# A change to a kernel

A Trainium2 kernel in raw Bass. Each change is traced through the code before it is run; then its result is given, and at the end why.

## The inputs

From the reference program:

~~~python
kernel_name = 'mk_metaformer_d2_conv_nhwc128_r4_4540d4'
~~~

The reference program's inputs, by name, type and shape:

~~~text
x: float32 [16, 24, 24, 32]
L0_conv_Wf: float32 [32, 68]
L0_conv_bf: float32 [68]
L0_conv_k0: float32 [3, 3, 1, 32]
L0_conv_k1: float32 [5, 5, 1, 32]
L0_conv_k2: float32 [7, 7, 1, 32]
L0_conv_Wh: float32 [32, 32]
L0_conv_bh: float32 [32]
L0_conv_gamma: float32 [32]
L0_conv_beta: float32 [32]
L0_conv_Wp: float32 [32, 32]
L0_conv_bp: float32 [32]
L0_ffn_W: float32 [32, 32]
L0_ffn_V: float32 [32, 32]
L0_ffn_gamma: float32 [32]
L0_ffn_beta: float32 [32]
L1_conv_in_w: float32 [128, 32]
L1_conv_conv_w: float32 [64, 4]
L1_conv_conv_b: float32 [64]
L1_conv_x_w: float32 [34, 64]
L1_conv_dt_w: float32 [64, 2]
L1_conv_dt_b: float32 [64]
L1_conv_A_log: float32 [64, 16]
L1_conv_D: float32 [64]
L1_conv_out_w: float32 [32, 64]
L1_ffn_router_w: float32 [32, 8]
L1_ffn_router_b: float32 [8]
L1_ffn_expert_w: float32 [8, 32, 32]
L1_ffn_expert_b: float32 [8, 32]
~~~

## The kernel

This version passes the check below. Parts that the changes do not touch are left out, as marked.

~~~python
import numpy as np
import concourse.bass as bass
from concourse import mybir
from contextlib import ExitStack
B, H, W, C = 16, 24, 24, 32
L = H * W
HALF = L // 2
BLOCK = 144
BLOCKS = L // BLOCK
GROUPS = 4
J = B // GROUPS
N = J * L
LEVELS = 3
KS = [3, 5, 7]
TAP0 = [0, 9, 34]
TAPS = 83
PAD = 3
HP, WP = H + 2 * PAD, W + 2 * PAD
CHUNK = 12
CHUNKS = L // CHUNK
WARM = 40
SETS = 2
JS = J // SETS
GROUP = 4
DI, DS, DC = 64, 16, 4
T2 = B * L
DR = 2
NTILES = B * DS
BR = 3 * 2 * DS
EX = 8
BANK = 512
TOK = 128
TI = N // TOK
NT = GROUPS * TI
XT = BANK // 128
BANKS_XT = (TI + XT - 1) // XT
MAIN = [("ident", 128), ("cent", 128), ("msel", 44), ("gavg", 128), ("fw", 128), ("vt", 128),
# ... lines 38 to 40 left out
FRONT = [("wctx", 128), ("wq", 128), ("wg0", 128), ("wg1", 128), ("wg2", 128), ("wg3", 128),
         ("wh", 128), ("wp", 128), ("unit", C), ("taps", TAPS), ("bctx", 1), ("bq", 1), ("bg", 4), ("bh", 1),
         ("gamma", 1), ("beta", 1), ("bp", 1)]
def places(fields):
    at, out = 0, {}
    for name, width in fields:
        out[name] = slice(at, at + width)
        at += width
    return out, at
MAIN_AT, MAIN_W = places(MAIN)
FRONT_AT, FRONT_W = places(FRONT)
def build_program(nc, x_in, main_in, front_in, rows_in, experts_in, out):
    f32, bf16, i32 = mybir.dt.float32, mybir.dt.bfloat16, mybir.dt.int32
    ALU, ACT, AX = mybir.AluOpType, mybir.ActivationFunctionType, mybir.AxisListType
    ctx = ExitStack()
    with ctx:
        def sb(name, shape, dt=f32):
            return ctx.enter_context(nc.sbuf_tensor(name, shape, dt))[:, :]
        def sem(name):
            return ctx.enter_context(nc.semaphore(name))
        PM = sb("main_params", [128, MAIN_W])
        EWB = sb("experts", [128, GROUPS * EX * C])
        RSEL = sb("row_selectors", [128, BLOCKS * 128])
        IDLE = sb("idle", [128, BANK], bf16)
        STD = sb("std", [128, BLOCK])
        EBS = sb("expert_bias", [96, 2 * EX * C], bf16)
        ONB = sb("bf16_ones", [96, TOK], bf16)
        XCW = sb("conv_weights", [128, DC * DI])
        X = sb("residual", [128, N])
        XN = sb("normed", [128, N])
        RING = sb("ring", [128, 8 * L])
        EPS = sb("eps", [128, 3])
        SM = sb("small", [128, 128])
        WDT = sb("w_dt", [128, 128])
        FLAG = sb("flag", [1, 1], i32)
        SEL = sb("selectors", [BR, DS * 128], bf16)
        NEGI = sb("neg_ident", [BR, BR], bf16)
        BCD = nc.dram_tensor("bc_rows", (B, 2, 2, DS, L), f32, kind="Internal").ap()
        BIG = sb("big", [128, 4 * T2])
        PS = ctx.enter_context(nc.psum_tensor("banks", [128, 8, BANK], f32))
        pos = [0]
        def big(cols):
            v = BIG[:, pos[0]:pos[0] + cols]
            pos[0] += cols
            assert pos[0] <= 4 * T2
            return v
        PF = big(FRONT_W)
        DIAG = big(TAPS * C)
        CP = [big(J * HP * WP).rearrange("p (j h w) -> p j h w", j=J, h=HP) for _ in range(2)]
        XNT = big(N)
        QS = big(N)
        GLOBAL = big(N)
        ALLC, ALLT = big(N), big(N)
        MT = big(N)
        XO = big(N)
        WPG = big(128)
        ACC = big(N).rearrange("p (a j h w) -> p a j h w", a=2, j=J, w=W)
        pos[0] = 0
        WX = big(N)
        YP = big(J * (L + 1)).rearrange("p (j t) -> p j t", j=J)
        STARTS = big(J * (CHUNKS - 1)).rearrange("p (j c) -> p j c", j=J)
        DIFF = big(J * (CHUNKS - 1)).rearrange("p (j c) -> p j c", j=J)
        SDIAG = big(128)
        EBF = big(2 * EX * C)
        EBT = big(EX * C).bitcast(bf16)
        pos[0] = 0
        XC = big(T2)
        GZ = big(T2)
        DT = [big(L) for _ in range(3)]
        DDIAG = big(128)
        CT = [big(2 * L) for _ in range(5)]
        BT = [big(L) for _ in range(3)]
        DECAY = [big(L) for _ in range(3)]
        DTX = [big(L) for _ in range(2)]
        SPLIT = [big(L // 2).bitcast(bf16)[0:BR, :] for _ in range(4)]
        STAGE = [big(L)[64:128, :] for _ in range(3)]
        XNR = BIG[:, pos[0]:pos[0] + N]
        TMP = [big(L) for _ in range(2)]
        MORE = big(2 * L)
        pos[0] = 0
        LG, PR, S1, S2, RST, CNT = (big(NT * EX) for _ in range(6))
        MROW = big(2 * NT)
        PROD = [big(2 * EX * C) for _ in range(6)]
        YT = big(NT * C)
        assert pos[0] <= T2
        SQ = RING[:, 0:N]
        SLOT_PAIR = ([RING[:, 2 * i * L:2 * (i + 1) * L] for i in range(4)] + [MORE] +
                     [XN[:, 2 * i * L:2 * (i + 1) * L] for i in range(2)])
        PAIRS = len(SLOT_PAIR)
        SLOT = [t[:, i * L:(i + 1) * L] for t in SLOT_PAIR for i in range(2)]
        SLOTS = len(SLOT)
        AEXP, ANEG = SM[:, 0:DS], SM[:, DS:2 * DS]
        GSUM, GTOTAL, GGLOB, BPG = SM[:, 32:40], SM[:, 40:44], SM[:, 44:48], SM[:, 50:51]
        MV, MEX, MEXT = SM[:, 48:50], SM[:, 52:54], SM[:, 54:56]
        NVAR, SDEV, RSD, BSCALE, BSHIFT, BBIAS, NDIFF = (SM[:, 56 + i:57 + i] for i in range(7))
        STATS, SPARE = SM[:, 64:64 + 48], SM[:, 112:128]
        Y_PAIR = 3
        POOL_U = (3, 7, 11, 15)
        V_AFTER, BC_AFTER = 6, 10
        AHEAD, POOL_AHEAD = 2, 4
        PREPARED = 2
        def par(name):
            return PM[:, MAIN_AT[name]]
        def fpar(name):
            return PF[:, FRONT_AT[name]]
        def pair(p, rows=slice(0, 128)):
            return PS[rows, 2 * p:2 * p + 2, 0:HALF]
        def row(p):
            return PS[:, 2 * p:2 * p + 2, :].rearrange("p a c -> p (a c)")[:, 0:L]
        def img(t, j, rows=slice(0, 128)):
            return t[rows, j * L:(j + 1) * L].rearrange("p (a c) -> p a c", a=2)
        def pair_matmul(p, lhsT, rhs, at, rows=slice(0, 128), start=True, stop=True, again=False):
            for a in range(2):
                last = nc.tensor.matmul(PS[rows, 2 * p + a, 0:HALF], lhsT,
                                        rhs[:, bass.ds(at + a * HALF, HALF)], start=start, stop=stop,
                                        skip_group_check=again)
            return last
# ... lines 158 to 194 left out
        out_mm, x3_part, x3_set = sem("out_mm"), sem("x3_part"), sem("x3_set")
        lg_mm, lg_step, lg_sub, lg_exp, weights_set = (sem("lg_mm"), sem("lg_step"), sem("lg_sub"), sem("lg_exp"),
                                                       sem("weights_set"))
        halved = sem("halved")
# ... lines 199 to 201 left out
        LINEAR = [("turn", 0), ("turn", 1), ("q", 0), ("q", 1), ("global", 0), ("global", 1),
                  ("gate0", 0), ("gate0", 1), ("gate1", 0), ("gate1", 1), ("gate2", 0), ("gate2", 1)]
        LIN_ACT = [u for u in LINEAR if u[0] in ("turn", "q", "global")]
        LIN_DVE = [u for u in LINEAR if u not in LIN_ACT]
        LINEAR_AFTER = {(1, 0): {3 + 2 * i: LINEAR[i] for i in range(6)},
                        (2, 0): {4 + 7 * i: LINEAR[6 + i] for i in range(4)},
                        (2, 1): {14: LINEAR[10], 26: LINEAR[11]}}
        GATE_AFTER = {(2, 0): {2: (0, 0), 5: (0, 1), 8: (1, 0), 11: (1, 1)}, (2, 1): {7: (2, 0)}}
        SHARE = {(0, 0): range(1, 9, 3), (0, 1): range(1, 9, 3), (1, 0): range(1, 22, 2), (1, 1): range(1, 22, 2),
                 (2, 0): range(2, 47, 3), (2, 1): list(range(2, 47, 3)) + [47, 48]}
        DVE_TAPS = {half: list(taps) for half, taps in SHARE.items()}
        PE_TAPS = {(l, a): [t for t in range(KS[l] ** 2) if t not in taps] for (l, a), taps in DVE_TAPS.items()}
        def window(src, l, t, a, j, rows=slice(0, 128)):
            r0 = PAD + a * H // 2 + t // KS[l] - KS[l] // 2
            c0 = PAD + t % KS[l] - KS[l] // 2
            return src[rows, j, r0:r0 + H // 2, c0:c0 + W]
        def below(l, t):
            return t // KS[l] > KS[l] // 2
        def gelus(l, a):
            return 2 * l + a if l < 2 else 4 + GROUPS * a
        POOL_TILES = [n for n in range(NTILES) if n % DS in POOL_U]
        DVE_TILES = [n for n in range(NTILES) if n % DS not in POOL_U]
        USERS = []
# ... lines 225 to 230 left out
        def released(user):
            kind, i = user
            if kind == "tile":
                return i + 1
            return (i - PREPARED) * DS + (V_AFTER - 0.7 if kind == "v" else BC_AFTER + 2.0)
        HELD, PLACES, OWNER_AHEAD = [None] * 3, {}, {}
# ... lines 237 to 240 left out
        def place_of(user):
            return PLACES[user]
        def wait_place(engine, user):
            if OWNER_AHEAD[user] is None:
                return
            kind, i = OWNER_AHEAD[user]
            engine.wait_ge({"tile": scanned, "v": v_set, "bc": low_set}[kind], i + 1)
        def late(n):
            owner = OWNER_AHEAD["tile", n]
            return owner is not None and released(owner) > n - 1.6
        def wait_slot(engine, n):
            if n >= SLOTS:
                engine.wait_ge(y_added, n - SLOTS + 1)
        def image(t, i):
            return t[:, i * L:(i + 1) * L]
        QUADS = [("conv", 0), ("conv", 1), ("conv", 2), ("rows", 0), ("conv", 3), ("rows", 1),
                 ("conv", 4), ("conv", 5), ("conv", 6), ("conv", 7)] + [("z", u) for u in range(2 * J)]
        QUAD_OF = {user: k % 2 for k, user in enumerate(QUADS)}
        def first_chunk(k):
            return max(0, -(k // CHUNK))
        def at_step(t, k, shift=0, images=slice(0, J)):
            c0 = first_chunk(k)
            return t[:, images, CHUNK * c0 + k + shift:CHUNK * (CHUNKS - 1) + k + shift + 1:CHUNK]
        def images_of(h):
            return slice(h * JS, (h + 1) * JS)
        def group_bank(g, h):
            return PS[:, 4 + 2 * h + g % 2, 0:GROUP * JS * CHUNKS].rearrange("p (k j c) -> p k j c", k=GROUP, j=JS)
        def step_place(k, h):
            g, i = (k + WARM) // GROUP, (k + WARM) % GROUP
            return group_bank(g, h)[:, i, :, first_chunk(k):]
        def slow_bank(k):
            return PS[:, k % 2, 0:J * CHUNKS]
        REC_STEPS = list(range(-WARM, CHUNK))
        def half_of(t, a):
            return t.rearrange("p (b h w) -> p b h w", b=GROUPS, w=W)[:, :, a * H // 2:(a + 1) * H // 2, :]
        def inside(cp, a):
            return cp[:, :, PAD + a * H // 2:PAD + (a + 1) * H // 2, PAD:PAD + W]
        def quad(q):
            return PS[:, 4 * q:4 * q + 4, 0:HALF]
        def quad_rows(q):
            return quad(q).rearrange("p b (h w) -> p b h w", w=W)
        def halves(t, a):
            return t.rearrange("p (y c) -> p y c", y=J)[:, :, a * HALF:(a + 1) * HALF]
        def quad_bank(q):
            return lambda r: 4 * q + r
        def own(w):
            return lambda r: w[:, C * r:C * (r + 1)]
        def plain(t, a):
            return lambda rows, c: t[rows, c * L + a * HALF:c * L + (a + 1) * HALF]
        def strips(bank, weights, src, start, stop):
            for r in range(GROUPS):
                rows = slice(C * r, C * (r + 1))
                for c in range(GROUPS):
                    last = nc.tensor.matmul(PS[C * c:C * (c + 1), bank(r), 0:HALF], weights(r)[rows, :], src(rows, c),
                                            start=start, stop=stop)
            return last
        def keep_warm(times, cols=BANK, bank=2):
            for _ in range(times):
                nc.tensor.matmul(PS[:, bank, 0:cols], IDLE[:, 0:128], IDLE[:, 0:cols], start=True, stop=True)
# ... lines 300 to 331 left out
        def bring_table(function, i):
            nc.scalar.activation(SPARE[:, i:i + 1], EPS[:, 0:1], function)
        def ln_act(act, n, eps):
            bring_table(ACT.Sqrt, n)
            for a in range(2):
                act.wait_ge(ln_cent, 2 * n + a + 1)
                nc.scalar.activation(halves(SQ, a), quad(a), ACT.Square).then_inc(ln_sq, 1)
            act.wait_ge(ln_var, n + 1)
            nc.scalar.activation(STD, PS[:, 0, 0:BLOCK], ACT.Sqrt, bias=EPS[:, eps:eps + 1]).then_inc(ln_std, 1)
        def ln_dve(dve, n, dst, aside=None):
            for a in range(2):
                dve.wait_ge(ln_sq, 2 * n + a + 1)
                nc.vector.tensor_copy(halves(dst, a), quad(a)).then_inc(ln_copy, 1)
            if aside is not None:
                aside()
            dve.wait_ge(ln_std, n + 1)
            nc.vector.reciprocal(STD, STD).then_inc(ln_rstd, 1)
            dve.wait_ge(ln_copy, 2 * n + 2)
            for a in range(2):
                dve.wait_ge(ln_back, 2 * n + a + 1)
                nc.vector.tensor_tensor(halves(dst, a), halves(dst, a), quad(a), ALU.mult).then_inc(ln_out, 1)
        def tokens(t, i):
            return t[:, i:N:TI]
        YT4 = YT.rearrange("p (g i c) -> p g i c", g=GROUPS, i=TI)
        POOL_SUMS = list(range(1, 2 * TI, 3))
        def wait_sums(engine, u):
            on_pool = len([v for v in POOL_SUMS if v < u])
            if u > on_pool:
                engine.wait_ge(ex_sum, u - on_pool)
            if on_pool:
                engine.wait_ge(ex_sum_pool, on_pool)
        def add_experts(dve, u):
            i, h = u // 2, u % 2
            dve.wait_ge(ex_prod, u + 1)
            nc.vector.tensor_reduce(YT4[:, 2 * h:2 * h + 2, i, :],
                                    PROD[u % 6].rearrange("p (t e c) -> p t c e", t=2, e=EX),
                                    AX.X, ALU.add).then_inc(ex_sum, 1)
        def finish_tiles(dve, m):
            i0, i1 = XT * m, min(XT * (m + 1), TI)
            dve.wait_ge(xt_mm, m + 1)
            wait_sums(dve, 2 * i1)
            here = YT4[:, :, i0:i1, :].rearrange("p g i c -> p i g c")
            res = PS[:, m % 2, 0:(i1 - i0) * 128].rearrange("p (i g c) -> p i g c", g=GROUPS, c=C)
            nc.vector.tensor_tensor(here, here, res, ALU.add).then_inc(yt_set, 1)
# ... lines 376 to 384 left out
            def store_rows(b):
                sp.wait_ge(staged, b + 1)
                sp.dma_start(BCD[b].rearrange("w d s t -> (w d s) t"), STAGE[b % 3]).then_inc(rows_stored[b % 3], 16)
            def spread_rows(dst, b, w, s, count, loaded):
                for d in range(2):
                    rows = BCD[b, w, d, s:s + count].rearrange("s t -> (s t)")
                    sp.dma_start(dst[d * DI:(d + 1) * DI, :], rows.unsqueeze(0).to_broadcast([DI, count * L])).then_inc(loaded, 16)
            def load_b(n):
                m = POOL_TILES.index(n)
                if m >= 3:
                    sp.wait_ge(u_pool, m - 2)
                spread_rows(BT[m % 3], n // DS, 0, n % DS, 1, b_loaded[m % 3])
            def load_c(k):
                if k >= 5:
                    sp.wait_ge(weighted, k - 4)
                spread_rows(CT[k % 5], 2 * k // DS, 1, 2 * k % DS, 2, c_loaded[k % 5])
# ... lines 401 to 420 left out
        def _(pool):
# ... lines 422 to 437 left out
            def step_sizes(b):
                pool.wait_ge(sp_set, b + 1)
                nc.gpsimd.tensor_tensor(DT[b % 3], DT[b % 3], TMP[b % 2], ALU.add).then_inc(dt_set, 1)
                pool.wait_ge(dt_set, b + 1)
                pool.wait_ge(xc_set, 2 * (b // GROUPS + 1))
                if b >= 2:
                    pool.wait_ge(u_dve, (b - 1) * (DS - len(POOL_U)))
                    pool.wait_ge(u_pool, (b - 1) * len(POOL_U))
                nc.gpsimd.tensor_tensor(DTX[b % 2], DT[b % 3], image(XC, b), ALU.mult).then_inc(dtx_set, 1)
            def inputs_on_pool(n):
                m = POOL_TILES.index(n)
                pool.wait_ge(b_loaded[m % 3], 32 * (m // 3 + 1))
                pool.wait_ge(dtx_set, n // DS + 1)
                wait_slot(pool, n)
                nc.gpsimd.tensor_tensor(SLOT[n % SLOTS], BT[m % 3], DTX[n // DS % 2], ALU.mult).then_inc(u_pool, 1)
            def weigh(k):
                pool.wait_ge(scanned, 2 * k + 2)
                pool.wait_ge(c_loaded[k % 5], 32 * (k // 5 + 1))
                slots = SLOT_PAIR[k % PAIRS]
                nc.gpsimd.tensor_tensor(slots, slots, CT[k % 5], ALU.mult).then_inc(weighted, 1)
# ... lines 458 to 465 left out
            for k, u in enumerate(POOL_SUMS):
                i, h = u // 2, u % 2
                halves = PROD[u % 6].rearrange("p (t r) -> p t r", t=2)
                pool.wait_ge(ex_prod, u + 1)
                for n, width in enumerate((4 * C, 2 * C)):
# ... lines 471 to 484 left out
            def linear_out(u):
                kind, a = u
                act.wait_ge(lin_mm, LINEAR.index(u) + 1)
                dst = {"turn": XNT, "q": QS, "global": GLOBAL}[kind]
                bias = {"turn": 0.0, "q": fpar("bq"), "global": fpar("bg")[:, LEVELS:LEVELS + 1]}[kind]
                nc.scalar.activation(half_of(dst, a), quad_rows(1), ACT.Identity, bias=bias).then_inc(lin_act, 1)
# ... lines 491 to 535 left out
            def four(t, j, a):
                return t[:, j * N // J * GROUPS:(j + 1) * N // J * GROUPS].rearrange("p (g c) -> p g c", g=GROUPS)[:, :, a * HALF:(a + 1) * HALF]
            def step_inputs(b, p):
                act.wait_ge(v_mm, b + 1)
                if b >= 3:
                    act.wait_ge(dtx_set, b - 2)
                nc.scalar.activation(img(DT[b % 3], 0), pair(p), ACT.Identity, bias=par("dtb")).then_inc(v_set, 1)
            def stage_rows(b, p):
                act.wait_ge(bc_mm, b + 1)
                if b >= 3:
                    act.wait_ge(rows_stored[b % 3], 16 * (b // 3))
                nc.scalar.activation(img(STAGE[b % 3], 0, slice(0, 64)), pair(p, slice(64, 128)), ACT.Copy).then_inc(staged, 1)
                if b >= 4:
                    act.wait_ge(u_dve, (b - 3) * (DS - len(POOL_U)))
                nc.scalar.activation(img(SPLIT[b % 4], 0, slice(0, 96)), pair(p, slice(0, 96)), ACT.Copy).then_inc(high_set, 1)
            def middle(b, p):
                act.wait_ge(rest_mm, b + 1)
                nc.scalar.activation(img(SPLIT[b % 4], 0, slice(0, 64)), pair(p, slice(0, 64)), ACT.Copy).then_inc(middle_set, 1)
            def low(b, p):
                act.wait_ge(last_mm, b + 1)
                nc.scalar.activation(img(SPLIT[b % 4], 0, slice(0, 32)), pair(p, slice(0, 32)), ACT.Copy).then_inc(low_set, 1)
            def conv_out(u):
                act.wait_ge(conv_mm, u + 1)
                nc.scalar.activation(four(XC, u // 2, u % 2), quad(QUAD_OF[("conv", u)]), ACT.Silu, bias=par("convb")).then_inc(xc_set, 1)
            def z_out(u):
                act.wait_ge(z_mm, u + 1)
                nc.scalar.activation(four(GZ, u // 2, u % 2), quad(QUAD_OF[("z", u)]), ACT.Silu).then_inc(z_set, 1)
# ... lines 563 to 626 left out
        def _(dve):
# ... lines 628 to 663 left out
                            dve.wait_ge(gelu_set, 2 * l)
                        tap = fpar("taps")[:, TAP0[l] + t:TAP0[l] + t + 1]
                        for j in range(J):
                            if k == 0:
                                nc.vector.tensor_scalar(ACC[:, a, j], window(src, l, t, a, j), tap, None,
                                                        ALU.mult).then_inc(tap_dve, 1)
                            else:
                                dve.wait_ge(tap_dve, done - J + 1)
                                nc.vector.scalar_tensor_tensor(out=ACC[:, a, j], in0=window(src, l, t, a, j), scalar=tap,
                                                               in1=ACC[:, a, j], op0=ALU.mult, op1=ALU.add).then_inc(tap_dve, 1)
                            done += 1
                        g = GATE_AFTER.get((l, a), {}).get(k)
                        if g is not None:
                            gate(*g)
            nc.vector.tensor_scalar(WPG, fpar("wp"), fpar("gamma"), None, ALU.mult).then_inc(wpg_set, 1)
            gate(2, 1)
            dve.wait_ge(glob_set, 1)
            dve.wait_ge(lin_act, len(LIN_ACT))
            dve.wait_ge(half_added, 2 * GROUPS)
            for j in range(J):
                here = slice(j * L, (j + 1) * L)
                nc.vector.scalar_tensor_tensor(out=ALLC[:, here], in0=GLOBAL[:, here], scalar=GGLOB[:, j:j + 1],
                                               in1=ALLC[:, here], op0=ALU.mult, op1=ALU.add).then_inc(glob_added, 1)
            dve.wait_ge(mod_mm, 1)
            for a in range(2):
                nc.vector.scalar_tensor_tensor(out=halves(XO, a), in0=quad(a), scalar=fpar("bh"), in1=halves(QS, a),
                                               op0=ALU.add, op1=ALU.mult).then_inc(xo_set, 1)
            def proj_bias():
                dve.wait_ge(bp_mm, 1)
                nc.vector.tensor_tensor(BPG, PS[:, 1, 0:1], fpar("bp"), ALU.add).then_inc(bp_set, 1)
            ln_dve(dve, 1, XN, proj_bias)
            dve.wait_ge(bp_set, 1)
            for a in range(2):
                dve.wait_ge(proj_mm, a + 1)
                nc.vector.scalar_tensor_tensor(out=halves(X, a), in0=quad(a), scalar=BPG, in1=halves(X, a),
                                               op0=ALU.add, op1=ALU.add).then_inc(x1_set, 1)
            ln_dve(dve, 2, XN)
            nc.vector.memset(YP[:, :, 0:1], 0.0).then_inc(y_zero, 1)
            nc.vector.memset(at_step(YP, -WARM), 0.0).then_inc(y_zero, 1)
            for i in range(2 * J):
                dve.wait_ge(wx_mm, i // J + 1)
                nc.vector.bn_stats(STATS[:, 6 * i:6 * i + 6], PS[:, i, 0:HALF]).then_inc(stats_set, 1)
            dve.wait_ge(stats_set, 2 * J)
            steps = [0]
            def step(ins):
                steps[0] += 1
                ins.then_inc(bn_step, 1)
                dve.wait_ge(bn_step, steps[0])
            step(nc.vector.bn_aggr(MV, STATS))
            step(nc.vector.tensor_copy(MEX[:, 0:1], MV[:, 0:1]))
            step(nc.vector.scalar_tensor_tensor(out=MEX[:, 1:2], in0=MV[:, 0:1], scalar=MV[:, 0:1], in1=MV[:, 1:2],
                                                op0=ALU.mult, op1=ALU.add))
            dve.wait_ge(stats_mm, 1)
            mean = MEXT[:, 0:1]
            step(nc.vector.tensor_copy(MEXT, PS[:, 0, 0:2]))
            nc.vector.scalar_tensor_tensor(out=NVAR, in0=mean, scalar=mean, in1=MEXT[:, 1:2],
                                           op0=ALU.mult, op1=ALU.subtract).then_inc(var_set, 1)
            dve.wait_ge(sdev_set, 1)
            step(nc.vector.reciprocal(RSD, SDEV))
            step(nc.vector.tensor_tensor(BSCALE, RSD, par("fgam"), ALU.mult))
            step(nc.vector.scalar_tensor_tensor(out=BSHIFT, in0=mean, scalar=BSCALE, in1=par("fbet"),
                                                op0=ALU.mult, op1=ALU.subtract))
            def drive_group(g):
                q, r = -((GROUP * g - WARM) // CHUNK), (GROUP * g - WARM) % CHUNK
                c0 = max(0, q)
                for h in range(SETS):
                    if g >= 2:
                        dve.wait_ge(rec_y[h], GROUP * (g - 1))
                    dve.wait_ge(wx_set, 2)
                    wx = WX.rearrange("p (j c k) -> p j c k", j=J, k=CHUNK)[:, images_of(h), c0 - q:CHUNKS - q, r:r + GROUP]
                    nc.vector.tensor_scalar(group_bank(g, h)[:, :, :, c0:].rearrange("p k j c -> p j c k"), wx, BSCALE, BSHIFT,
                                            ALU.mult, ALU.subtract).then_inc(driven[h], 1)
            dve.wait_ge(banks_open, 1)
            for g in range(2):
                drive_group(g)
            nc.vector.tensor_scalar(SDIAG, par("ident"), BSCALE, None, ALU.mult).then_inc(sdiag_set, 1)
            nc.vector.tensor_scalar(BBIAS, BSHIFT, -1.0, None, ALU.mult).then_inc(sdiag_set, 1)
            nc.vector.memset(ONB, 1.0).then_inc(eb_step, 1)
            n_eb = [1]
            def estep(ins):
                n_eb[0] += 1
                ins.then_inc(eb_step, 1)
                dve.wait_ge(eb_step, n_eb[0])
            eb = par("eb")
            estep(nc.vector.tensor_copy(EBS[0:96, :], eb[0:96, :]))
            estep(nc.vector.tensor_tensor(EBF[0:96, :], eb[0:96, :], EBS[0:96, :], ALU.subtract))
            estep(nc.vector.tensor_copy(EBT[0:96, :], EBF[0:96, :]))
            estep(nc.vector.tensor_copy(EBS[32:64, :], EBF[32:64, :]))
            estep(nc.vector.tensor_tensor(EBF[0:96, :], EBF[0:96, :], EBT[0:96, :], ALU.subtract))
            nc.vector.tensor_copy(EBS[64:96, :], EBF[64:96, :]).then_inc(eb_set, 1)
            drive_group(2)
            dve.wait_ge(main_loaded, 16)
            nc.vector.tensor_tensor(XCW.rearrange("p (k d) -> p k d", k=DC), par("convw").rearrange("p (k d) -> p k d", k=DC),
                                    par("inwx").unsqueeze(1).to_broadcast([128, DC, DI]), ALU.mult).then_inc(xcw_set, 1)
            nc.vector.tensor_copy(SEL.rearrange("p (k c) -> p k c", c=DI),
                                  par("bsel")[0:BR, :].unsqueeze(2).to_broadcast([BR, 2 * DS, DI])).then_inc(sel_set, 1)
            drive_group(3)
            nc.vector.tensor_scalar(NEGI[:, :], par("ident")[0:BR, 0:BR], -1.0, None, ALU.mult).then_inc(sel_set, 1)
            nc.vector.tensor_scalar(DDIAG, par("ident"), par("dvec"), None, ALU.mult).then_inc(sel_set, 1)
            dve.wait_ge(wdt_mm, 1)
            nc.vector.tensor_copy(WDT[:, :], PS[:, 1, 0:128]).then_inc(wdt_set, 1)
            for g in range(4, len(REC_STEPS) // GROUP):
                if g == WARM // GROUP + 2:
                    for h in range(SETS):
                        dve.wait_ge(rec_y[h], WARM)
                    nc.vector.tensor_copy(STARTS, YP[:, :, CHUNK:L:CHUNK]).then_inc(starts_saved, 1)
                drive_group(g)
            dve.wait_ge(starts_saved, 1)
            for h in range(SETS):
                dve.wait_ge(rec_y[h], len(REC_STEPS))
            nc.vector.tensor_tensor(DIFF, YP[:, :, CHUNK:L:CHUNK], STARTS, ALU.not_equal).then_inc(diff_step, 1)
            dve.wait_ge(diff_step, 1)
            nc.vector.tensor_reduce(NDIFF, DIFF, AX.XY, ALU.max).then_inc(ndiff_set, 1)
            dve.wait_ge(count_mm, 1)
            nc.vector.tensor_scalar(FLAG[0:1, 0:1], PS[0:1, 0, 0:1], 1.0, None, ALU.min).then_inc(flag_set, 1)
            dve.wait_ge(rec_done, 1)
            for a in range(2):
                nc.vector.tensor_tensor(halves(X, a), halves(X, a), YP[:, :, 1 + a * HALF:1 + (a + 1) * HALF],
                                        ALU.add).then_inc(x2_set, 1)
            ln_dve(dve, 3, XN)
            dve.wait_ge(aexp_set, 1)
            nc.vector.tensor_scalar(ANEG, AEXP, -1.0, None, ALU.mult).then_inc(a_set, 1)
            def inputs_on_dve(n):
                m = DVE_TILES.index(n)
                dve.wait_ge(b_spread, m + 1)
                dve.wait_ge(dtx_set, n // DS + 1)
                u = row(place_of(("tile", n)))
                nc.vector.tensor_tensor(u, u, DTX[n // DS % 2], ALU.mult).then_inc(u_dve, 1)
            def scan(n):
                dve.wait_ge(decay_set, n + 1)
                slot, place = SLOT[n % SLOTS], row(place_of(("tile", n)))
                if n in POOL_TILES:
                    dve.wait_ge(u_pool, POOL_TILES.index(n) + 1)
                    nc.vector.tensor_tensor_scan(slot, place, slot, 0.0, ALU.mult, ALU.add).then_inc(scanned, 1)
                else:
                    m = DVE_TILES.index(n)
                    dve.wait_ge(u_dve, m + 1)
                    wait_slot(dve, n)
                    nc.vector.tensor_tensor_scan(slot, DECAY[m % 3], place, 0.0, ALU.mult, ALU.add).then_inc(scanned, 1)
            def gate_image(b):
                dve.wait_ge(y_added, DS * (b + 1))
                dve.wait_ge(z_set, 2 * (b // GROUPS + 1))
                nc.vector.tensor_tensor(img(GZ, b), img(GZ, b), pair(Y_PAIR), ALU.mult).then_inc(gated_y, 1)
            for n in range(-AHEAD, NTILES):
                if n == 10:
                    dve.wait_ge(z_mm, 2 * J)
                if n >= 0:
                    scan(n)
                for m in (n + 1, n + 2):
                    if m in DVE_TILES and m - (1 if late(m) else 2) == n:
                        inputs_on_dve(m)
                if n >= DS and n % DS == 5:
                    gate_image(n // DS - 1)
            gate_image(B - 1)
            for j in range(J):
                for d in range(2):
                    p = 2 * (j % 2) + d
                    dve.wait_ge(out_mm, 2 * j + d + 1)
                    if d == 1:
                        dve.wait_ge(x3_part, j + 1)
                    nc.vector.tensor_tensor(img(X, j), pair(p), img(X, j), ALU.add).then_inc(x3_set if d else x3_part, 1)
            ln_dve(dve, 4, XN)
            n_lg = [0]
            def lstep(ins):
                n_lg[0] += 1
                ins.then_inc(lg_step, 1)
                dve.wait_ge(lg_step, n_lg[0])
            def t3(t):
                return t.rearrange("p (n e) -> p n e", e=EX)
            def over(t):
                return t.unsqueeze(2).to_broadcast([TOK, NT, EX])
            m = MROW[:, 0:NT]
            lstep(nc.vector.memset(RST, 1.0))
            lstep(nc.vector.memset(t3(RST)[:, :, 0:1], 0.0))
            dve.wait_ge(lg_mm, 1)
            rb = par("rb").unsqueeze(1).to_broadcast([TOK, NT // 2, EX])
            for h in range(2):
                lstep(nc.vector.tensor_tensor(t3(LG)[:, h * NT // 2:(h + 1) * NT // 2, :],
                                              PS[:, h, 0:NT // 2 * EX].rearrange("p (n e) -> p n e", e=EX), rb, ALU.add))
            lstep(nc.vector.tensor_reduce(m, t3(LG), AX.X, ALU.max))
            nc.vector.tensor_tensor(t3(LG), t3(LG), over(m), ALU.subtract).then_inc(lg_sub, 1)
            dve.wait_ge(lg_exp, 1)
            lstep(nc.vector.tensor_reduce(m, t3(LG), AX.X, ALU.add))
            lstep(nc.vector.reciprocal(m, m))
            lstep(nc.vector.tensor_tensor(t3(PR), t3(LG), over(m), ALU.mult))
            def first_largest(probs, sel, best):
                lstep(nc.vector.tensor_reduce(best, t3(probs), AX.X, ALU.max))
                lstep(nc.vector.tensor_tensor(t3(sel), t3(probs), over(best), ALU.is_equal))
                lstep(nc.vector.tensor_tensor_scan(CNT, RST, sel, 0.0, ALU.mult, ALU.add))
                lstep(nc.vector.scalar_tensor_tensor(out=sel, in0=CNT, scalar=1.0, in1=sel,
                                                     op0=ALU.is_equal, op1=ALU.mult))
            first_largest(PR, S1, m)
            m2 = MROW[:, NT:2 * NT]
            lstep(nc.vector.scalar_tensor_tensor(out=LG, in0=S1, scalar=-2.0, in1=PR,
                                                 op0=ALU.mult, op1=ALU.add))
            first_largest(LG, S2, m2)
            lstep(nc.vector.tensor_tensor(S1, S1, S2, ALU.add))
            lstep(nc.vector.tensor_tensor(S1, S1, PR, ALU.mult))
            lstep(nc.vector.tensor_tensor(m, m, m2, ALU.add))
            lstep(nc.vector.reciprocal(m, m))
            nc.vector.tensor_tensor(t3(PR), t3(S1), over(m), ALU.mult).then_inc(weights_set, 1)
            dve.wait_ge(weights_set, 1)
            for u in range(2 * TI):
                i, h = u // 2, u % 2
                dve.wait_ge(ex_mm, u + 1)
                if u >= 6:
                    wait_sums(dve, u - 5)
                n = GROUPS * i + 2 * h
                wts = t3(PR)[:, n:n + 2, :].unsqueeze(3).to_broadcast([TOK, 2, EX, C])
                nc.vector.tensor_tensor(PROD[u % 6].rearrange("p (t e c) -> p t e c", t=2, e=EX),
                                        PS[:, 2 + u % 6, :].rearrange("p (t e c) -> p t e c", t=2, e=EX),
                                        wts, ALU.mult).then_inc(ex_prod, 1)
                if u >= 1 and u - 1 not in POOL_SUMS:
                    add_experts(dve, u - 1)
                if i >= 1 and i % XT == 1 and h == 1 and i > 1:
                    finish_tiles(dve, i // XT - 1)
            add_experts(dve, 2 * TI - 1)
            finish_tiles(dve, BANKS_XT - 1)
        @block.tensor
        def _(pe):
            pe.wait_ge(consts_set, 1)
            keep_warm(12)
            pe.wait_ge(first_loaded, 16)
            ln_pe(pe, 0, X, lambda a: pe.wait_ge(x_loaded[a], 16))
            pe.wait_ge(front_loaded, 16)
            pe.wait_ge(main_loaded, 16)
            for a in range(2):
                pe.wait_ge(ln_out, a + 1)
                strips(quad_bank(a), own(fpar("wctx")), plain(XN, a), True, True).then_inc(ctx_mm, 1)
            def linear(u, q):
                kind, a = u
                k = LINEAR.index(u)
                src = XN if kind in ("turn", "gate1") else XNT
                if src is XNT:
                    pe.wait_ge(lin_act, 2)
                if k >= 1:
                    before = LINEAR[k - 1]
                    if before in LIN_ACT:
                        pe.wait_ge(lin_act, LIN_ACT.index(before) + 1)
                    else:
                        pe.wait_ge(gated, GROUPS * (LIN_DVE.index(before) + 1))
                w = {"turn": par("ident"), "q": fpar("wq"), "global": fpar("wg3"), "gate0": fpar("wg0"),
                     "gate1": fpar("wg1"), "gate2": fpar("wg2")}[kind]
                strips(quad_bank(q), own(w), plain(src, a), True, True).then_inc(lin_mm, 1)
            pe.wait_ge(ctx_act, 1)
            summed = 0
            for l in range(LEVELS):
                src = CP[l % 2]
                pe.wait_ge(diag_made, l + 1)
                if l >= 1:
                    pe.wait_ge(gelu_set, 2 * l - 1)
                for a in range(2):
                    if (l, a) == (1, 1):
                        pe.wait_ge(lin_act, len(LIN_ACT))
                    if (l, a) == (2, 1):
                        pe.wait_ge(gated, 4 * GROUPS)
                    for i, t in enumerate(PE_TAPS[l, a]):
                        if a == 0 and below(l, t) and not below(l, PE_TAPS[l, a][i - 1]):
                            if l == 0:
                                pe.wait_ge(ctx_dve, 1)
                            else:
                                pe.wait_ge(gelu_set, 2 * l)
                        n = TAP0[l] + t
                        strips(quad_bank(a), lambda r: DIAG[:, n * C:(n + 1) * C],
                               lambda rows, c: window(src, l, t, a, c, rows), i == 0, False)
                        u = LINEAR_AFTER.get((l, a), {}).get(i)
                        if u is not None:
                            if u == ("gate2", 0):
                                pe.wait_ge(gelu_set, 4 + GROUPS)
                            if a == 0:
                                pe.wait_ge(gelu_set, 2 * l)
                            linear(u, 1 - a)
                    summed += J * len(DVE_TAPS[l, a])
                    pe.wait_ge(tap_dve, summed)
                    strips(quad_bank(a), own(par("ident")), lambda rows, c: ACC[rows, a, c], False, True).then_inc(tap_mm, 1)
            pe.wait_ge(gelu_set, 4 + 2 * GROUPS)
            pe.wait_ge(gated, 6 * GROUPS)
            for a in range(2):
                strips(quad_bank(a), own(fpar("wh")), plain(ALLT, a), True, False)
            for j in range(J):
                pe.wait_ge(glob_added, j + 1)
                for a in range(2):
                    last = nc.tensor.matmul(PS[:, 4 * a + j, 0:HALF], fpar("wh"),
                                            ALLC[:, j * L + a * HALF:j * L + (a + 1) * HALF], start=False, stop=True)
            last.then_inc(mod_mm, 1)
            def proj_bias():
                nc.tensor.matmul(PS[:, 1, 0:1], fpar("wp"), fpar("beta"), start=True, stop=True).then_inc(bp_mm, 1)
            ln_pe(pe, 1, XO, lambda a: pe.wait_ge(xo_set, a + 1), turn=True, aside=proj_bias)
            pe.wait_ge(wpg_set, 1)
            for a in range(2):
                pe.wait_ge(ln_out, 2 * 1 + a + 1)
                strips(quad_bank(a), own(WPG), plain(XN, a), True, True).then_inc(proj_mm, 1)
            ln_pe(pe, 2, X, lambda a: pe.wait_ge(x1_set, a + 1), turn=True)
            for a in range(2):
                pe.wait_ge(ln_out, 2 * 2 + a + 1)
                strips(quad_bank(a), own(par("fw")), plain(XN, a), True, True).then_inc(wx_mm, 1)
            pe.wait_ge(wx_set, 1)
            nc.tensor.matmul(PS[:, 1, 0:128], par("xwd")[0:4, :], par("dtw")[0:4, :], start=True, stop=True).then_inc(wdt_mm, 1)
            keep_warm(4)
            pe.wait_ge(bn_step, 3)
            nc.tensor.matmul(PS[:, 0, 0:2], par("gavg"), MEX, start=True, stop=True).then_inc(stats_mm, 1)
            pe.wait_ge(wx_set, 2)
            for bank in range(4, 4 + 2 * SETS):
                last = nc.tensor.matmul(PS[:, bank, :], IDLE[:, 0:128], IDLE, start=True, stop=True)
            last.then_inc(banks_open, 1)
            pe.wait_ge(y_zero, 2)
            keep_warm(4)
            for q, k in enumerate(REC_STEPS):
                for h in range(SETS):
                    if q % GROUP == 0:
                        pe.wait_ge(driven[h], q // GROUP + 1)
                    if q >= 1:
                        pe.wait_ge(rec_y[h], q)
                    nc.tensor.matmul(step_place(k, h), par("vt"), at_step(YP, k, 0, images_of(h)), start=False, stop=True,
                                     skip_group_check=True).then_inc(rec_mm[h], 1)
                    keep_warm(1, 128)
            pe.wait_ge(ndiff_set, 1)
            nc.tensor.matmul(PS[0:1, 0, 0:1], NDIFF, par("ones"), start=True, stop=True).then_inc(count_mm, 1)
            pe.wait_ge(flag_set, 1)
            moved = pe.value_load(FLAG[0:1, 0:1], min_val=0, max_val=1)
            with pe.If(moved == 1):
                pe.wait_ge(sdiag_set, 2)
                with pe.Fori(0, CHUNKS - 1) as p:
                    for k in range(CHUNK):
                        pe.wait_ge(slow_y, p * CHUNK + (k + 1))
                        nc.tensor.matmul(slow_bank(k), SDIAG, at_step(WX.rearrange("p (j t) -> p j t", j=J), k),
                                         start=True, stop=False)
                        nc.tensor.matmul(slow_bank(k), par("vt"), at_step(YP, k), start=False, stop=True).then_inc(slow_mm, 1)
            ln_pe(pe, 3, X, lambda a: pe.wait_ge(x2_set, a + 1))
            pe.wait_ge(ln_out, 2 * 3 + 2)
            pe.wait_ge(xcw_set, 1)
            def conv_unit(u):
                q, j, a = QUAD_OF[("conv", u)], u // 2, u % 2
                pe.wait_ge(turned, J + j + 1)
                for k in reversed(range(DC)):
                    first = max(a * HALF, DC - 1 - k)
                    rhs = slice(j * L + first - (DC - 1) + k, j * L + (a + 1) * HALF - (DC - 1) + k)
                    for d, src in enumerate((XN, XNR)):
                        for g in range(GROUPS):
                            c = slice(C * g, C * (g + 1))
                            last = nc.tensor.matmul(PS[d * DI:(d + 1) * DI, 4 * q + g, first - a * HALF:HALF],
                                                    XCW[c, k * DI:(k + 1) * DI], src[c, rhs],
                                                    start=k == DC - 1, stop=k == 0)
                last.then_inc(conv_mm, 1)
            def z_unit(u):
                q, at = QUAD_OF[("z", u)], u * HALF
                for d, src in enumerate((XN, XNR)):
                    for g in range(GROUPS):
                        c = slice(C * g, C * (g + 1))
                        last = nc.tensor.matmul(PS[d * DI:(d + 1) * DI, 4 * q + g, 0:HALF], par("inwz")[c, :],
                                                src[c, at:at + HALF], start=True, stop=True)
                last.then_inc(z_mm, 1)
            def v_rows(b, p):
                pair_matmul(p, WDT, XC, b * L).then_inc(v_mm, 1)
            def bc_rows(b, p):
                pair_matmul(p, par("bcw"), XC, b * L).then_inc(bc_mm, 1)
            def take_high(b, p):
                pe.wait_ge(high_set, b + 1)
                pair_matmul(p, NEGI[:, 0:64], SPLIT[b % 4], 0, slice(0, 64), start=False, again=True).then_inc(rest_mm, 1)
            def take_middle(b, p):
                pe.wait_ge(middle_set, b + 1)
                pair_matmul(p, NEGI[:, 0:32], SPLIT[b % 4], 0, slice(0, 32), start=False, again=True).then_inc(last_mm, 1)
            pe.wait_ge(wdt_set, 1)
            pe.wait_ge(sel_set, 3)
            for k, user in enumerate(QUADS):
                if k >= 2:
                    kind, i = QUADS[k - 2]
                    pe.wait_ge({"conv": xc_set, "z": z_set, "rows": low_set}[kind], i + 1)
                kind, i = user
                if kind == "conv":
                    conv_unit(i)
                elif kind == "z":
                    z_unit(i)
                else:
                    pe.wait_ge(xc_set, 2)
                    v_rows(i, 2 * QUAD_OF[user])
                    bc_rows(i, 2 * QUAD_OF[user] + 1)
                if k >= 1 and QUADS[k - 1][0] == "rows":
                    b = QUADS[k - 1][1]
                    take_high(b, 2 * QUAD_OF[QUADS[k - 1]] + 1)
                    take_middle(b, 2 * QUAD_OF[QUADS[k - 1]] + 1)
            pe.wait_ge(z_set, 2 * J)
            def spread_b(n):
                b, s = n // DS, n % DS
                place = place_of(("tile", n))
                wait_place(pe, ("tile", n))
                if s == 0:
                    pe.wait_ge(low_set, b + 1)
                lhsT = SEL[:, s * 128:(s + 1) * 128]
                nc.tensor.matmul(PS[:, 2 * place, :], lhsT, SPLIT[b % 4][:, 0:BANK], start=True, stop=True)
                nc.tensor.matmul(PS[:, 2 * place + 1, 0:L - BANK], lhsT, SPLIT[b % 4][:, BANK:L],
                                 start=True, stop=True).then_inc(b_spread, 1)
            def add_state(n):
                b, s = n // DS, n % DS
                if s == 0:
                    if b >= 1:
                        pe.wait_ge(gated_y, b)
                    pair_matmul(Y_PAIR, DDIAG, XC, b * L, stop=False)
                pe.wait_ge(weighted, n // 2 + 1)
                pair_matmul(Y_PAIR, par("ident"), SLOT[n % SLOTS], 0, start=False, stop=s == DS - 1).then_inc(y_added, 1)
            ADDS = [[-6],[-5],[-4],[-3],[-2],[-1],[0],[1],[2],[3],[4],[5],[6],[7],[8],[9]]
            for n in range(-AHEAD, NTILES + 6):
                m = n + AHEAD
                b = m // DS + PREPARED
                adds = [n // DS * DS + s for s in ADDS[n % DS] if n >= 0 and 0 <= n // DS * DS + s < NTILES]
                if b < B and m % DS == V_AFTER:
                    wait_place(pe, ("v", b))
                    v_rows(b, place_of(("v", b)))
                if b < B and m % DS == BC_AFTER:
                    wait_place(pe, ("bc", b))
                    bc_rows(b, place_of(("bc", b)))
                if m in DVE_TILES and not late(m):
                    spread_b(m)
                for s in adds:
                    add_state(s)
                if m in DVE_TILES and late(m):
                    spread_b(m)
                if b < B and m % DS == BC_AFTER + 1:
                    take_high(b, place_of(("bc", b)))
                if b < B and m % DS == BC_AFTER + 2:
                    take_middle(b, place_of(("bc", b)))
            for j in range(J):
                pe.wait_ge(gated_y, B if j == 1 else GROUPS * (j + 1))
                if j >= 2:
                    pe.wait_ge(x3_set, j - 1)
                for d in range(2):
                    p, r = 2 * (j % 2) + d, slice(d * DI, (d + 1) * DI)
                    for a in range(2):
                        for g in range(GROUPS):
                            y = GZ[r, (GROUPS * j + g) * L:(GROUPS * j + g + 1) * L]
                            if d == 1:
                                y = y[:, ::-1]
                            last = nc.tensor.matmul(PS[C * g:C * (g + 1), 2 * p + a, 0:HALF], par("outw")[r, :],
                                                    y[:, a * HALF:(a + 1) * HALF], start=True, stop=True)
                    last.then_inc(out_mm, 1)
            ln_pe(pe, 4, X, lambda a: pe.wait_ge(x3_set, J))
            pe.wait_ge(ln_out, 2 * 4 + 2)
            for i in range(TI):
                last = nc.tensor.matmul(PS[:, i // (TI // 2), i % (TI // 2) * GROUPS * EX:(i % (TI // 2) + 1) * GROUPS * EX],
                                        tokens(XN, i), par("rw"), start=True, stop=True)
            last.then_inc(lg_mm, 1)
            pe.wait_ge(eb_set, 1)
            pe.wait_ge(experts_loaded, 16)
            pe.wait_ge(lg_step, 4)
            for i in range(TI):
                if i % XT == 0:
                    m = i // XT
                    if m >= 2:
                        pe.wait_ge(yt_set, m - 1)
                    for k in range(i, min(i + XT, TI)):
                        last = nc.tensor.matmul(PS[:, m % 2, (k - i) * 128:(k - i + 1) * 128], tokens(X, k),
                                                par("ident"), start=True, stop=True)
                    last.then_inc(xt_mm, 1)
                for h in range(2):
                    u = 2 * i + h
                    if u >= 6:
                        pe.wait_ge(ex_prod, u - 5)
                    nc.tensor.matmul(PS[:, 2 + u % 6, :], tokens(XN, i), EWB[:, h * 2 * EX * C:(h + 1) * 2 * EX * C],
                                     start=True, stop=False)
                    nc.tensor.matmul(PS[:, 2 + u % 6, :], ONB, EBS, start=False, stop=True).then_inc(ex_mm, 1)
def lay_out(inputs):
    a = {k: np.asarray(v) for k, v in inputs.items()}
    f = np.float32
    x = np.ascontiguousarray(a["x"].reshape(GROUPS, J, L, C).transpose(0, 3, 1, 2)).reshape(128, N)
    def blocks(w, times=GROUPS):
        r, c = w.shape
        o = np.zeros((times * r, times * c), f)
        for i in range(times):
            o[i * r:(i + 1) * r, i * c:(i + 1) * c] = w
        return o
    def down(w, times=GROUPS):
        return np.tile(w.reshape(w.shape[0], -1), (times, 1))
    main, front = np.zeros((128, MAIN_W), f), np.zeros((128, FRONT_W), f)
    def put(name, w):
        where = MAIN_AT if name in MAIN_AT else FRONT_AT
        (main if name in MAIN_AT else front)[0:w.shape[0], where[name]] = w
    eye, one = np.eye(128, dtype=f), blocks(np.full((C, C), 1.0 / C, f))
    put("ident", eye)
    put("cent", eye - one)
    msel = np.zeros((GROUPS, C, 44), f)
    for g in range(GROUPS):
        msel[g, :, 12 + g] = 1.0 / C
    put("msel", msel.reshape(128, 44))
    rows = np.zeros((J, 2 * BLOCKS, GROUPS, BLOCKS, GROUPS, C), f)
    for q in range(BLOCKS):
        for g in range(GROUPS):
            rows[:, q, g, q, g, :] = 1.0
    rows = rows.reshape(128, BLOCKS * 128)
    put("gavg", np.tile(np.eye(C, dtype=f) / GROUPS, (GROUPS, GROUPS)))
    put("ones", np.ones((128, 1), f))
    wf, bf = a["L0_conv_Wf"], a["L0_conv_bf"]
    put("wq", blocks(wf[:, 0:C]))
    put("wctx", blocks(wf[:, C:2 * C]))
    for l in range(LEVELS + 1):
        put(f"wg{l}", blocks(np.tile(wf[:, 2 * C + l:2 * C + l + 1], (1, C))))
    put("bq", down(bf[0:C]))
    put("bctx", down(bf[C:2 * C]))
    put("bg", np.tile(bf[2 * C:].reshape(1, -1), (128, 1)))
    put("wh", blocks(a["L0_conv_Wh"]))
    put("wp", blocks(a["L0_conv_Wp"]))
    put("unit", np.tile(np.eye(C, dtype=f), (GROUPS, 1)))
    put("taps", np.concatenate([down(a[f"L0_conv_k{l}"].reshape(-1, C).T) for l in range(LEVELS)], 1))
    for name, key in (("bh", "bh"), ("gamma", "gamma"), ("beta", "beta"), ("bp", "bp")):
        put(name, down(a["L0_conv_" + key]))
    put("fw", blocks(a["L0_ffn_W"].T))
    put("vt", blocks(a["L0_ffn_V"].T))
    put("fgam", down(a["L0_ffn_gamma"]))
    put("fbet", down(a["L0_ffn_beta"]))
    iw, xw = a["L1_conv_in_w"], a["L1_conv_x_w"]
    put("inwx", np.tile(iw[0:DI].T, (GROUPS, 1)))
    put("inwz", np.tile(iw[DI:].T, (GROUPS, 1)))
    put("convw", np.tile(a["L1_conv_conv_w"].T.reshape(1, DC * DI), (128, 1)))
    put("xwd", blocks(xw[0:DR], 2))
    put("dtw", blocks(a["L1_conv_dt_w"].T, 2))
    bcw = np.zeros((2, DI, 4, 2, DS), f)
    for d in range(2):
        for part in range(4):
            w = 1 if part == 3 else 0
            bcw[d, :, part, d] = xw[DR + w * DS:DR + (w + 1) * DS].T
    put("bcw", bcw.reshape(128, 128))
    bsel = np.zeros((3, 2, DS, DS, 2), f)
    for d in range(2):
        for i in range(DS):
            bsel[:, d, i, i, d] = 1.0
    put("bsel", bsel.reshape(BR, 2 * DS))
    put("outw", down(a["L1_conv_out_w"].T, 2))
    put("convb", down(a["L1_conv_conv_b"], 2))
    put("dvec", down(a["L1_conv_D"], 2))
    put("dtb", down(a["L1_conv_dt_b"], 2))
    put("alog", down(a["L1_conv_A_log"], 2))
    put("rw", blocks(a["L1_ffn_router_w"]))
    put("rb", np.tile(a["L1_ffn_router_b"].reshape(1, EX), (128, 1)))
    experts = blocks(np.ascontiguousarray(a["L1_ffn_expert_w"].transpose(1, 0, 2)).reshape(C, EX * C))
    eb = np.zeros((96, 2 * EX * C), f)
    eb[0:96:32] = np.tile(a["L1_ffn_expert_b"].reshape(1, EX * C), (1, 2))
    put("eb", eb)
    return {"x_in": x, "main_in": main, "front_in": front, "rows_in": rows, "experts_in": experts}
def kernel(**inputs):
    import concourse.bacc as bacc
    from concourse.bass_utils import run_bass_kernel_spmd
    nc = bacc.Bacc("TRN2", target_bir_lowering=False, num_devices=1)
    arrays = lay_out(inputs)
    args = [nc.dram_tensor(name, a.shape, mybir.dt.float32, kind="ExternalInput").ap() for name, a in arrays.items()]
    out = nc.dram_tensor("out", (B * L, C), mybir.dt.float32, kind="ExternalOutput").ap()
    build_program(nc, *args, out)
    r = run_bass_kernel_spmd(nc, [arrays], core_ids=[0])
    return r.results[0]["out"].reshape(B, H, W, C)
~~~

## The check

Each version is built for the chip and then run in the instruction-level simulator with its race detector on. The run must end, and the outputs must be finite and agree with the reference within bounds. A version can fail by a data race, a semaphore race, a deadlock, NaN or inf, wrong values, a read of memory that it has not written, or a refusal by the build. The simulator fills memory that was never written with NaN and refuses most reads of bytes that still belong to an earlier tile. The race detector takes semaphore waits and drains, with what follows from them, as order. Queue order serves between TensorE's matmuls and transposes, except in the row-tile case below; on another engine it does not order a compute instruction's write after an earlier compute instruction's read, whatever the distance. It also counts as data races, when nothing orders them, two engines on one PSUM bank and 32-partition quadrant, reads included; two matmuls from different row tiles of one tiling mode into one bank and quadrant; and two Pool instructions in which different Q7 cores both read or both write the same 16 partitions, the cores being counted from each operand's start partition. A wait on an engine's compute instruction covers its earlier compute instructions. Most reads of SBUF or PSUM bytes last written under another tensor's name are refused, padding included.

## Change 1, to the kernel above

~~~diff
--- before.py
+++ after.py
@@ -836,6 +836,8 @@
             lstep(nc.vector.memset(RST, 1.0))
             lstep(nc.vector.memset(t3(RST)[:, :, 0:1], 0.0))
             dve.wait_ge(lg_mm, 1)
+            lstep(nc.vector.transpose(PROD[0][:,0:288], PS[:, 0, 0:288]))
+            lstep(nc.vector.transpose(PROD[1][:,0:192], PROD[0][:,0:192]))
             rb = par("rb").unsqueeze(1).to_broadcast([TOK, NT // 2, EX])
             for h in range(2):
                 lstep(nc.vector.tensor_tensor(t3(LG)[:, h * NT // 2:(h + 1) * NT // 2, :],
@@ -1104,7 +1106,7 @@
             last.then_inc(lg_mm, 1)
             pe.wait_ge(eb_set, 1)
             pe.wait_ge(experts_loaded, 16)
-            pe.wait_ge(lg_step, 4)
+            pe.wait_ge(lg_step, 6)
             for i in range(TI):
                 if i % XT == 0:
                     m = i // XT
~~~

### Trace

1. Hunk by hunk.
   - Hunk 1 adds two Vector instructions between `dve.wait_ge(lg_mm, 1)` and the `rb` line. The first is a transpose of `PS[:, 0, 0:288]` into `PROD[0][:,0:288]`. The second is a transpose of `PROD[0][:,0:192]` into `PROD[1][:,0:192]`. Both go through `lstep`, so both touch `lg_step`. The memory touched is PSUM bank 0 and two parts of `BIG`.
   - Hunk 2 raises the Tensor engine's wait on `lg_step` from 4 to 6.

2. Sizes. N = J*L = 4*576 = 2304, TI = 18, NT = 72, so NT*EX = 576 and NT//2*EX = 288. `PROD` tiles are 2*8*32 = 512 columns of fp32. Both new outputs (288 and 192 columns) fit inside their tiles, and 288 fits the 512-word bank.

3. Is every one of the 288 PSUM columns written before the transpose reads it? The logits loop writes bank `i // 9` at columns `i % 9 * 32` to `+32`. Trip i=0 writes bank 0, columns 0:32; i=8 writes bank 0, 256:288; i=9 moves to bank 1 at 0:32; i=17 ends at 288. `tokens(XN, i)` is `t[:, i:N:18]`, 128 columns, so all 128 partitions are filled. `last.then_inc(lg_mm, 1)` is on the last matmul, and the Trainium skill's TensorE page says matmuls complete in program order. The read is covered exactly.

4. Operand rules. The Vector engine may read PSUM and write SBUF, and the Trainium skill on VectorE gives its transpose as independent 32×32 blocks. 128, 288 and 192 all divide by 32: 4×9 and 4×6 blocks. Input and output shapes and dtypes agree, and all start at partition 0. The skill gives no dtype list for fp32 in this path, so a small build risk stays.

5. Does the second transpose read stale or unwritten data? `lstep` does `ins.then_inc(lg_step, 1)` and then `dve.wait_ge(lg_step, n_lg[0])`. The first transpose is therefore complete before the second starts, and columns 0:192 lie inside 0:288. The values are finite logits under the same tensor `BIG`.

6. Semaphore count, by hand: memset `RST` 1, memset of its first column 2, transposes 3 and 4, the two `rb` adds 5 and 6. The adds read banks 0 and 1. Previously they were 3 and 4, matching `wait_ge(lg_step, 4)`; now `wait_ge(lg_step, 6)` lands on the second add. After it the Tensor engine writes `PS[:, m % 2, ...]` with m=0 in bank 0, then m=1 in bank 1. Had 4 stayed, bank 0 would race with the adds; with 6 that opening is shut. Later `lstep` calls use the running counter, so their own waits shift along. The Vector engine needs nothing from the Tensor engine between values 3 and 6, so no cycle forms.

7. Could the new early writes to `PROD` strike bytes still in use? Offsets: six areas of 576 make 3456, `MROW` adds 144, so `PROD[0]` starts at 3600 and `PROD[1]` covers 4112 to 4624. These overlie `XC` images 6 to 8. Their Tensor readers (`v_rows`, `bc_rows`, the `DDIAG` matmul) precede the logits, covered by `lg_mm`. The Pool reader is `DT * XC`, incrementing `dtx_set`; `inputs_on_dve` waits on `dtx_set` up to 16 in the last image. The ACT writes of `XC` are carried by `xc_set` into those Pool and Tensor waits. Every earlier access is ordered.

8. Later accesses of the same bytes: at u=0 and u=1 the Vector engine overwrites `PROD[0]` and `PROD[1]` in full, 512 columns, after the `lstep` waits. Pool and `add_experts` read only after `ex_prod`. No transposed value survives into a result.

9. Bank 0 neighbours: `ln_act` reads bank 0 for layer norm 4 and posts `ln_std`, which `ln_dve(dve, 4, XN)` awaits earlier. The ACT softmax lines are left out; their printed partners are `lg_sub` and `lg_exp`, which sit after the adds and keep their values. No other printed wait uses `lg_step`.

10. Weighing. The additions are dead work with a matching threshold change. The riskiest access is the transpose's read of bank 0 against the Tensor engine's later write, closed by `pe.wait_ge(lg_step, 6)`. What remains is a possible refusal of the fp32 transpose by the builder, which nothing printed supports. A pass is forecast.

Verdict before the run: it passes the check (chance of passing: 90 in 100).

### Result

The version passed the check.

## Why change 1 passed

A near version failed with a data race:

~~~text
PsumBankConflict: PSUM bank conflict (core 0): PE WRITE(banks) and the earlier DVE READ(banks) both use PSUM bank 0, partitions 0-31, and nothing orders them: the earlier instruction is DVE instruction #855 and engine PE is only synchronized with DVE instructions through #854.
Prior Instruction I-5136 : DVE TensorTensor wait:S[lg_step]>=4 out=[dt.float32@big_set:[[36864, 128], [1, 288]]] in=[dt.float32@banks_set:[[4096, 128], [1, 288]], dt.float32@main_params_set+1548:[[2090, 128], [0, 36], [1, 8]]] op=AluOpType.add  update:S[lg_step]++1
[cut]
~~~

From that version to this one:

~~~diff
--- before.py
+++ after.py
@@ -1107,5 +1107,5 @@
             pe.wait_ge(eb_set, 1)
             pe.wait_ge(experts_loaded, 16)
-            pe.wait_ge(lg_step, 4)
+            pe.wait_ge(lg_step, 6)
             for i in range(TI):
                 if i % XT == 0:
~~~

The exposed spot is PSUM bank 0. The two router adds, `PS[:, h, 0:NT // 2 * EX]`, read bank 0 at h=0 and bank 1 at h=1. The Tensor engine then overwrites those banks through `PS[:, m % 2, ...]`, and at m=0, in bank 0, only its wait on `lg_step` holds it back; the m=1 write to bank 1 also comes after waits on `ex_prod`.

The steps now count: memsets 1 and 2, transposes 3 and 4, adds 5 and 6. `pe.wait_ge(lg_step, 6)` therefore covers both adds. In the kernel before the change, 4 did the same job, because the adds were steps 3 and 4.

The near version kept 4, which is reached when the second transpose completes. Its message fits: I-5136 is a DVE TensorTensor that itself waits `S[lg_step]>=4` and reads 288 columns of `banks_set`, so it is the first add. The Tensor engine was synchronized only through #854, one instruction before #855. The message does not print the PE instruction; it is likely the first transpose-by-`ident` matmul, m=0.

The rule comes from the Trainium skill's PSUM page: two engines on one bank and quadrant must be ordered by a semaphore. The transposes add no new danger. Their source is complete at `lg_mm`, `lstep` orders the second after the first, and apart from the second transpose's read of `PROD[0]`, the `PROD` contents are overwritten before use.

The trace in hindsight. The forecast was right. Step 6 decided it: adds at 5 and 6, threshold 6. It also foresaw the near version's failure, with one slip: "bank 0 would race with the adds" is true only of the first add, since h=0 reads bank 0 and h=1 reads bank 1. Step 10 named the wrong riskiest access: the transpose's read of bank 0 is step 3, which a threshold of 4 already covers, and the read that needed 6 in place of 4 was the first add's, step 5. The other recounted numbers hold, among them 288 columns per bank, `PROD[0]` at 3600 and `PROD[1]` at 4112 to 4624.

Step 4 left the fp32 transpose's legality as a doubt; the pass settles it for the build and the simulator, not for the chip. Step 9 leaned partly on the left-out ACT softmax lines, through their printed partners `lg_sub` and `lg_exp`.

To carry over. When instructions that increment a counted semaphore are inserted ahead of the ones another engine waits for, recount which instruction the old threshold now names, and check that every read of the PSUM bank about to be overwritten falls at or below the new one.
